# A change to a kernel

A Trainium2 kernel in Tile for eight cores. Each change is traced through the code before it is run; then its result is given, and at the end why.

## The inputs

From the reference program:

~~~python
kernel_name = 'mk_adaln_d1_jaxref_r4_8f7cc7'
_drawn_inputs = setup_float32
def setup_float32(seed: int=0):
    np.random.seed(seed)
    _w = jnp.asarray
    def _L0_attn_setup():
        import jax, jax.numpy as jnp
        import numpy as np
        import math
        DIM = 256
        H = 16
        DK = DIM // H
        SEG = 128
        NN = 2
        DIL = 4
        B, L = (2, 2048)
        def _attn(q, k, v):
            scores = jnp.einsum('bshqd,bshkd->bshqk', q, k) / math.sqrt(q.shape[-1])
            a = jax.nn.softmax(scores, axis=-1)
            return jnp.einsum('bshqk,bshkd->bshqd', a, v)
        key = jax.random.key(0)
        ks = jax.random.split(key, 9)
        scale = 1.0 / math.sqrt(DIM)
        def lin(k):
            return jax.random.normal(k, (DIM, DIM), jnp.float32) * scale
        return {'x': jax.random.normal(ks[0], (B, L, DIM), jnp.float32), 'Wq': lin(ks[1]), 'bq': jnp.zeros((DIM,), jnp.float32), 'Wk': lin(ks[2]), 'bk': jnp.zeros((DIM,), jnp.float32), 'Wv': lin(ks[3]), 'bv': jnp.zeros((DIM,), jnp.float32), 'Wo': lin(ks[4]), 'bo': jnp.zeros((DIM,), jnp.float32)}
    _L0_attn_in = _L0_attn_setup()
    def _L0_ffn_setup():
        import jax, jax.numpy as jnp
        import numpy as np
        B, N, D, E, R, K = (4, 512, 256, 8, 64, 2)
        key = jax.random.key(0)
        ks = jax.random.split(key, 5)
        scale = 0.02
        return {'x': jax.random.normal(ks[0], (B, N, D), dtype=jnp.float32), 'gate_w': jax.random.normal(ks[1], (D, E), dtype=jnp.float32) * scale, 'Wu': jax.random.normal(ks[2], (E, D, R), dtype=jnp.float32) * scale, 'Wv': jax.random.normal(ks[3], (E, D, R), dtype=jnp.float32) * scale, 'Wo': jax.random.normal(ks[4], (E, R, D), dtype=jnp.float32) * scale}
    _L0_ffn_in = _L0_ffn_setup()
    _L0_c = _w((lambda *s: np.random.randn(*s).astype(np.float32) * 0.05)(8, 256))
    _L0_wmod = _w((lambda *s: np.random.randn(*s).astype(np.float32) * 0.05)(256, 6 * 256) * 256 ** (-0.5))
    _d = {'L0_attn_x': _L0_attn_in['x'], 'L0_attn_Wq': _L0_attn_in['Wq'], 'L0_attn_bq': _L0_attn_in['bq'], 'L0_attn_Wk': _L0_attn_in['Wk'], 'L0_attn_bk': _L0_attn_in['bk'], 'L0_attn_Wv': _L0_attn_in['Wv'], 'L0_attn_bv': _L0_attn_in['bv'], 'L0_attn_Wo': _L0_attn_in['Wo'], 'L0_attn_bo': _L0_attn_in['bo'], 'L0_ffn_gate_w': _L0_ffn_in['gate_w'], 'L0_ffn_Wu': _L0_ffn_in['Wu'], 'L0_ffn_Wv': _L0_ffn_in['Wv'], 'L0_ffn_Wo': _L0_ffn_in['Wo'], 'L0_c': _L0_c, 'L0_wmod': _L0_wmod}
    _x0 = _d['L0_attn_x']
    _d['L0_attn_x'] = jax.random.normal(jax.random.fold_in(jax.random.key(0), 1), (8, 2048, 256), dtype=_x0.dtype)
    del _x0
    return _d
def setup_float32(seed=0):
    import zlib
    import numpy as np
    out = dict(_drawn_inputs(seed))
    spreads = {'L0_attn_bq': (0.0, 0.8),
     'L0_attn_bk': (0.0, 0.8),
     'L0_attn_bv': (0.0, 0.1),
     'L0_attn_bo': (0.0, 0.332)}
    factors = {'L0_ffn_gate_w': 8.0, 'L0_ffn_Wu': 8.0, 'L0_ffn_Wv': 8.0, 'L0_ffn_Wo': 8.0}
    for name, (base, spread) in spreads.items():
        noise = np.random.default_rng([zlib.crc32(name.encode()), seed]).standard_normal(out[name].shape)
        drawn = base * np.exp(spread * noise) if base else spread * noise
        out[name] = jnp.asarray(drawn.astype(out[name].dtype))
    for name, factor in factors.items():
        out[name] = (out[name] * factor).astype(out[name].dtype)
    return out
def setup_inputs():
    return {k: jnp.asarray(v).astype(jnp.bfloat16) for k, v in setup_float32(0).items()}
~~~

## The kernel

This version passes the check below.

~~~python
import ml_dtypes
import numpy as np
import concourse.bass as bass
from concourse import mybir
from concourse.libnrt import (
    PhysicalAddress,
    get_dma_mask_from_physical,
    logical_to_physical_core_id,
)
BF = mybir.dt.bfloat16
F32 = mybir.dt.float32
U32 = mybir.dt.uint32
ACT = mybir.ActivationFunctionType
ALU = mybir.AluOpType
AX = mybir.AxisListType
ENG = mybir.EngineType
ALL = ("core_a", "core_b", "hbm")
NSEG, NH, DK = 16, 16, 16
OFFS = (-2, 1, -1, 2)
EPS = 1e-5
CHUNKS = ((0, 4), (4, 4), (8, 4), (12, 1), (13, 3))
BATCH = {39: (0, 1), 57: (2, 3)}
X2B = 3
def input_shard_spec():
    return {
        "L0_attn_x": (ALL, None, None),
        "L0_c": (ALL, None),
    }
def kernel(tc, ins, outs):
    nc = tc.nc
    out = outs[0]
    x_d = ins["L0_attn_x"]
    V, S, G, T = nc.vector, nc.scalar, nc.gpsimd, nc.tensor
    bf = ml_dtypes.bfloat16
    sel_np = np.zeros((8, 4, 128), np.float32)
    for m in range(4):
        for e in range(2):
            sel_np[2 * m + e, m, 64 * e:64 * e + 64] = 1.0
    cst_np = np.zeros((128, 12), np.float32)
    p = np.arange(128)
    cst_np[:, 0] = (p // 16) % 2 == 0
    cst_np[:, 1] = (p // 16) % 2 == 1
    cst_np[:, 2] = EPS
    cst_np[:, 4:12] = np.arange(8)[None, :]
    idn = np.concatenate([np.eye(128), 0.25 * np.eye(128)], axis=1)
    ident_d = nc.inline_tensor(idn.astype(bf), "ident")
    sel_d = nc.inline_tensor(sel_np.astype(bf), "sel")
    cst_d = nc.inline_tensor(cst_np, "cst")
    import contextlib
    with contextlib.ExitStack() as ex:
        cp = ex.enter_context(tc.sbuf_pool(name="const", bufs=1))
        wk = ex.enter_context(tc.sbuf_pool(name="work", bufs=2))
        psS = ex.enter_context(tc.psum_pool(name="psS", bufs=4))
        psO = ex.enter_context(tc.psum_pool(name="psO", bufs=2))
        psM = ex.enter_context(tc.psum_pool(name="psM", bufs=2))
        rp = ex.enter_context(tc.tile_pool(name="rp", bufs=1, space=bass.MemoryType.DRAM))
        dr = ex.enter_context(tc.tile_pool(name="dr", bufs=2, space=bass.MemoryType.DRAM))
        def const(shape, dt, name):
            return cp.tile(shape, dt, name=name)
        x_sb = const([128, NSEG, 256], BF, "x_sb")
        c_col = const([128, 2], BF, "c_col")
        wmod = const([128, 2, 1536], BF, "wmod")
        wq = const([128, 2, 256], BF, "wq")
        wkk = const([128, 2, 256], BF, "wkk")
        wv = const([128, 2, 256], BF, "wv")
        wo = const([128, 2, 256], BF, "wo")
        bcols = const([128, 4, 2], BF, "bcols")
        bo_b = const([128, 256], BF, "bo_b")
        gw = const([128, 2, 8], BF, "gw")
        wu = const([128, 2, 8, 64], BF, "wu")
        wvf = const([128, 2, 8, 64], BF, "wvf")
        wof = const([128, 4, 256], BF, "wof")
        cst = const([128, 12], F32, "cst")
        idt = const([128, 2, 128], BF, "idt")
        sel = const([8, 4, 128], BF, "sel")
        ident, ident4 = idt[:, 0], idt[:, 1]
        mE, mO, epsc = cst[:, 0:1], cst[:, 1:2], cst[:, 2:3]
        iota8 = cst[:, 4:12]
        bq, bk, bv, bo_c = (bcols[:, i] for i in range(4))
        D = nc.sync.dma_start
        wmod_d = ins["L0_wmod"].rearrange("(k p) n -> p k n", p=128)
        def load_x(g):
            D(x_sb[:, g * 4:(g + 1) * 4, :],
              x_d[0, g * 512:(g + 1) * 512, :].rearrange("(t p) c -> p t c", p=128))
        def load_w(t, n):
            D(t[:], ins["L0_attn_" + n].rearrange("(k p) n -> p k n", p=128))
        S.dma_start(c_col[:], ins["L0_c"][0, :].rearrange("(k p) -> p k", p=128))
        S.dma_start(cst[:], cst_d[:])
        load_x(0)
        S.dma_start(wmod[:, :, 0:512], wmod_d[:, :, 0:512])
        D(idt[:], ident_d[:].rearrange("p (i q) -> p i q", i=2))
        S.preload_act_table_set("natural_log_exp_and_others")
        load_w(wkk, "Wk")
        for i, n in enumerate(("bq", "bk")):
            G.dma_start(bcols[:, i], ins["L0_attn_" + n].rearrange("(k p) -> p k", p=128))
        load_w(wq, "Wq")
        load_w(wv, "Wv")
        load_x(1)
        D(wmod[:, :, 512:1024], wmod_d[:, :, 512:1024])
        load_w(wo, "Wo")
        D(wmod[:, :, 1024:1536], wmod_d[:, :, 1024:1536])
        for i, n in enumerate(("bv", "bo")):
            G.dma_start(bcols[:, 2 + i], ins["L0_attn_" + n].rearrange("(k p) -> p k", p=128))
        D(bo_b[:], ins["L0_attn_bo"][:].partition_broadcast(128))
        D(gw[:], ins["L0_ffn_gate_w"].rearrange("(k p) n -> p k n", p=128))
        D(wof[:], ins["L0_ffn_Wo"].rearrange("(m e) r n -> (e r) m n", e=2))
        load_x(2)
        load_x(3)
        for k in range(2):
            D(wu[:, k], ins["L0_ffn_Wu"][:, k * 128:(k + 1) * 128, :].rearrange("e p r -> p e r"))
            D(wvf[:, k], ins["L0_ffn_Wv"][:, k * 128:(k + 1) * 128, :].rearrange("e p r -> p e r"))
        D(sel[:], sel_d[:])
        kT = const([128, 2, 2048], BF, "kT")
        kd = const([128, 2, 19, 2, 32], BF, "kd")
        qEO = const([128, 2, NSEG, 2, 128], BF, "qEO")
        v_sb = const([128, NSEG, NH, 17], BF, "v_sb")
        VD = const([128, NSEG, 4, NH * 17], BF, "VD")
        xT = const([128, NSEG, 2, 128], BF, "xT")
        VDh = VD.rearrange("p s g (h d) -> p s g h d", d=17)
        V.memset(kd[:, :, 0:3, 0], 0.0)
        V.memset(kd[:, :, 16:19, 1], 0.0)
        V.memset(v_sb[:, :, :, 16:17], 1.0)
        def zero_vd(eng, segs):
            for s in segs:
                eng.memset(VD[:, s], 0.0)
                for s_, g in ((0, 0), (0, 2), (1, 0), (14, 3), (15, 1), (15, 3)):
                    if s_ == s:
                        eng.memset(VDh[32 * g:32 * g + 32, s, g, :, 16:17], 1.0)
        zero_vd(V, range(6))
        wz = const([128, 512], BF, "wz")
        V.memset(wz[:], 0.0)
        pwz = psM.tile([128, 512], F32, name="pwz", tag="m")
        for _ in range(14):
            T.matmul(pwz[:], wz[:, 0:128], wz[:], start=True, stop=True)
        ec = const([128, 2], F32, "ec")
        rc = const([128, 2], F32, "rc")
        scf = const([128, 2], F32, "scf")
        schl = const([128, 2, 2], BF, "schl")
        schf = const([128, 2, 2], F32, "schf")
        mod = const([128, 12], F32, "mod")
        ca = const([128, 2], F32, "ca")
        cb = const([128, 2], F32, "cb")
        bqkf = const([128, 2, 2], F32, "bqkf")
        bqf, bkf = bqkf[:, 0], bqkf[:, 1]
        S.activation(ec[:], c_col[:], ACT.Exp, scale=-1.0)
        V.tensor_scalar(ec[:], ec[:], 1.0, None, ALU.add)
        V.reciprocal(rc[:], ec[:])
        V.tensor_tensor(scf[:], c_col[:], rc[:], ALU.mult)
        V.tensor_copy(schl[:, :, 0], scf[:])
        V.tensor_tensor(schl[:, :, 1], scf[:], schl[:, :, 0], ALU.subtract)
        def mod_cols(j0, j1):
            pm = psM.tile([128, 512], F32, name="pm", tag="m")
            for j in range(j0, j1):
                for k in range(2):
                    T.matmul(pm[:, 2 * (j - j0):2 * (j - j0) + 2], wmod[:, k, j * 128:(j + 1) * 128], schl[:, k],
                             start=k == 0, stop=k == 1)
            V.tensor_reduce(mod[:, j0:j1], pm[:, 0:2 * (j1 - j0)].rearrange("p (j i) -> p j i", i=2), AX.X, ALU.add)
        mod_cols(0, 4)
        sa, sb = mod[:, 0:2], mod[:, 6:8]
        V.tensor_scalar(ca[:], mod[:, 2:4], 1.0, None, ALU.add)
        def ln_scale(mv, n, name):
            ln = wk.tile([128, n], F32, name=name + "_ln")
            rs = wk.tile([128, n], F32, name=name + "_rs")
            nm = wk.tile([128, n], F32, name=name + "_nm")
            S.activation(ln[:], mv[:, :, 1], ACT.Ln, bias=epsc)
            S.activation(rs[:], ln[:], ACT.Exp, scale=-0.5)
            V.scalar_tensor_tensor(nm[:], mv[:, :, 0], -1.0, rs[:], ALU.mult, ALU.mult)
            return rs, nm
        def ln_apply(eng, src_of, n, mv, name):
            rs, nm = ln_scale(mv, n, name)
            xh = wk.tile([128, n, 256], BF, name=name + "_xh")
            for t in range(n):
                eng.tensor_scalar(xh[:, t], src_of(t), rs[:, t:t + 1], nm[:, t:t + 1], ALU.mult, ALU.add)
            return xh, rs
        def transpose_mod(xh, hT, ct, n, scale, bias, on_act=False):
            pt = psM.tile([128, n * 128], BF, name="pt", tag="m")
            for t in range(n):
                T.transpose(pt[:, t * 128:(t + 1) * 128], xh[:, t, ct * 128:(ct + 1) * 128], ident)
            if on_act:
                S.activation(hT[:, ct], pt[:], ACT.Identity, bias=bias[:, ct:ct + 1], scale=scale[:, ct:ct + 1])
            else:
                V.tensor_scalar(hT[:, ct], pt[:], scale[:, ct:ct + 1], bias[:, ct:ct + 1], ALU.mult, ALU.add)
        clk = dict(pe=0.0, act=0.0)
        def pe(cols):
            clk["pe"] += cols / 2.1
        def stats1(g):
            st = wk.tile([128, 4, 6], F32, name="st1")
            mv = wk.tile([128, 4, 2], F32, name="mv1")
            for t in range(4):
                V.bn_stats(st[:, t], x_sb[:, g * 4 + t])
                V.bn_aggr(mv[:, t], st[:, t])
            return mv
        def qkv(g):
            first = g == 0
            mv = stats1(g)
            if not first:
                zero_vd(G, range(4 * g + 2, min(4 * g + 6, NSEG)))
                yield 1500
            xh, _ = ln_apply(V if first else G, lambda t: x_sb[:, g * 4 + t], 4, mv, "l1")
            yield 4000
            hT = wk.tile([128, 2, 512], BF, name="l1_hT")
            for ct in range(2):
                transpose_mod(xh, hT, ct, 4, ca, sa, on_act=first and ct == 1)
                pe(512)
                yield 300 + 1500 * ct
            if first:
                V.tensor_copy(bqkf[:], bcols[:, 0:2])
            def k_part(ct):
                cs = slice(ct * 128, ct * 128 + 128)
                pk = psM.tile([128, 512], F32, name="pk", tag="m")
                for k in range(2):
                    T.matmul(pk[:], wkk[:, k, cs], hT[:, k], start=k == 0, stop=k == 1)
                pe(1024)
                sl = slice(g * 512, (g + 1) * 512)
                if first:
                    S.activation(kT[:, ct, sl], pk[:], ACT.Identity, bias=bkf[:, ct:ct + 1])
                else:
                    V.tensor_scalar(kT[:, ct, sl], pk[:], bkf[:, ct:ct + 1], None, ALU.add)
                src = kT[:, ct, sl].rearrange("p (n t) -> p n t", t=128)[:, :, 0:128:4]
                eng = V if first else G
                eng.tensor_copy(kd[:, ct, g * 4:g * 4 + 4, 1], src)
                eng.tensor_copy(kd[:, ct, g * 4 + 3:g * 4 + 7, 0], src)
            def q_part(ct):
                cs = slice(ct * 128, ct * 128 + 128)
                pq = psM.tile([128, 512], F32, name="pq", tag="m")
                for k in range(2):
                    T.matmul(pq[:], wq[:, k, cs], hT[:, k], start=k == 0, stop=k == 1)
                pe(1024)
                qt = wk.tile([128, 4, 128], BF, name="qt")
                V.tensor_scalar(qt[:], pq.rearrange("p (n t) -> p n t", t=128), bqf[:, ct:ct + 1], None, ALU.add)
                eng = V
                eng.tensor_scalar(qEO[:, ct, g * 4:g * 4 + 4, 0], qt[:], mE, None, ALU.mult)
                eng.tensor_scalar(qEO[:, ct, g * 4:g * 4 + 4, 1], qt[:], mO, None, ALU.mult)
            def v_part(t2):
                pv = psM.tile([128, 2, 256], F32, name="pv", tag="m")
                for t in range(2):
                    tt = t2 * 2 + t
                    for k in range(2):
                        T.matmul(pv[:, t], hT[:, k, tt * 128:(tt + 1) * 128], wv[:, k], start=k == 0, stop=k == 1)
                pe(1024)
                s0 = g * 4 + t2 * 2
                S.activation(v_sb[:, s0:s0 + 2, :, 0:16], pv.rearrange("p t (h d) -> p t h d", d=16), ACT.Identity)
                clk["act"] += 478
            k_part(0)
            yield 300
            q_part(0)
            done.add(("half", g))
            yield 300
            if not first:
                k_part(1)
                yield 300
                q_part(1)
                yield 300
            for t2 in range(2):
                v_part(t2)
                yield 300
            for gi, off in enumerate(OFFS):
                n0 = max(g * 4, off)
                n1 = min(g * 4 + 4, NSEG + off)
                D(VD[32 * gi:32 * gi + 32, n0 - off:n1 - off, gi, :],
                  v_sb[0:128:4, n0:n1].rearrange("p s h d -> p s (h d)"))
            done.add(("v", g))
            if first:
                yield 0
                k_part(1)
                yield 0
                q_part(1)
            done.add(g)
            yield 300
            for t2 in range(2):
                px = psM.tile([128, 2, 2, 128], BF, name="px", tag="m")
                for t in range(2):
                    for k in range(2):
                        T.transpose(px[:, t, k], x_sb[:, g * 4 + t2 * 2 + t, k * 128:(k + 1) * 128], ident)
                pe(512)
                s0 = g * 4 + t2 * 2
                S.activation(xT[:, s0:s0 + 2], px[:], ACT.Identity)
                clk["act"] += 478
                yield 300
        done = set()
        ones = const([128, 128], BF, "ones")
        onesf = const([128, 128], F32, "onesf")
        scb = const([128, 2, 2, 128], BF, "scb")
        bvb = const([128, 2, 128], BF, "bvb")
        bvf = const([128, 2, 2], F32, "bvf")
        gab = const([128, 512], F32, "gab")
        ga, gb = gab[:, 0:256], gab[:, 256:512]
        wo2 = const([128, 2, 272], BF, "wo2")
        wof2 = const([128, 4, 256], BF, "wof2")
        gbo = const([128, 256], F32, "gbo")
        brow = {nv: const([128, 256], F32, f"brow{nv}") for nv in (2, 3, 4)}
        gwf = const([128, 2, 8], F32, "gwf")
        G0 = const([128, 2, 8], F32, "G0")
        Gc = const([128, 2, 8], F32, "Gc")
        Gx = const([128, 2, 16], BF, "Gx")
        wo2T = const([128, 2, 2, 128], BF, "wo2T")
        WG = const([128, 2, 8], F32, "WG")
        gofs = const([128, 4, 16], F32, "gofs")
        def setup():
            G.memset(ones[:], 1.0)
            G.memset(onesf[:], 1.0)
            G.memset(gofs[:], 0.0)
            V.tensor_copy(schf[:], schl[:])
            for k in range(2):
                for i in range(2):
                    V.tensor_scalar(scb[:, k, i], ones[:], schf[:, k, i:i + 1], None, ALU.mult)
            mod_cols(4, 12)
            V.tensor_scalar(cb[:], mod[:, 8:10], 1.0, None, ALU.add)
            yield 1200
            for i, col in enumerate((512, 1280)):
                pg = psM.tile([128, 256], F32, name="pg", tag="m")
                for k in range(2):
                    for hl in range(2):
                        T.matmul(pg[:], scb[:, k, hl], wmod[:, k, col:col + 256],
                                 start=k == 0 and hl == 0, stop=k == 1 and hl == 1)
                g1 = wk.tile([128, 256], F32, name="g1", bufs=1)
                g2 = wk.tile([128, 256], F32, name="g2", bufs=1)
                g3 = wk.tile([128, 256], F32, name="g3", bufs=1)
                V.tensor_copy(g3[:], pg[:])
                G.tensor_scalar(g1[:], g3[:], 0.0, 2.0, ALU.is_ge, ALU.mult)
                V.tensor_scalar(g2[:], g3[:], 0.25, None, ALU.max)
                V.scalar_tensor_tensor(g2[:], g3[:], -1.0, g2[:], ALU.mult, ALU.max)
                V.scalar_tensor_tensor(gab[:, i * 256:i * 256 + 256], g1[:], 1.0, g2[:], ALU.subtract, ALU.mult)
                if i == 0:
                    for k in range(2):
                        V.tensor_tensor(wo2[:, k, 0:256], wo[:, k], ga, ALU.mult)
                    G.tensor_tensor(gbo[:], bo_b[:], ga, ALU.mult)
                else:
                    for m in range(4):
                        G.tensor_tensor(wof2[:, m], wof[:, m], gb, ALU.mult)
                pe(1024)
                yield 1200
            V.tensor_copy(bvf[:], bcols[:, 2:4])
            for k in range(2):
                V.tensor_scalar(bvb[:, k], ones[:], bvf[:, 0, k:k + 1], None, ALU.mult)
            pb = psM.tile([128, 256], F32, name="pb", tag="m")
            for k in range(2):
                T.matmul(pb[:], bvb[:, k], wo2[:, k, 0:256], start=k == 0, stop=k == 1)
            for nv in (2, 3, 4):
                V.scalar_tensor_tensor(brow[nv][:], pb[:], 1.0 + 0.25 * nv, gbo[:], ALU.mult, ALU.add)
            yield 1200
            G.tensor_copy(gwf[:], gw[:])
            for k in range(2):
                V.tensor_scalar(G0[:, k], gwf[:, k], cb[:, k:k + 1], None, ALU.mult)
            pc = psM.tile([128, 64], F32, name="pc", tag="m")
            for k in range(2):
                T.matmul(pc[:, 0:8], onesf[:], G0[:, k], start=k == 0, stop=k == 1)
            for k in range(2):
                V.scalar_tensor_tensor(Gc[:, k], pc[:, 0:8], -1.0 / 256, G0[:, k], ALU.mult, ALU.add)
            V.tensor_copy(Gx[:, :, 0:8], Gc[:])
            V.tensor_tensor(Gx[:, :, 8:16], Gc[:], Gx[:, :, 0:8], ALU.subtract)
            yield 1200
            pw2 = psM.tile([128, 2, 2, 128], BF, name="pw2", tag="m")
            for ka in range(2):
                for ko in range(2):
                    T.transpose(pw2[:, ko, ka], wo2[:, ka, ko * 128:(ko + 1) * 128], ident)
            V.tensor_copy(wo2T[:], pw2[:])
            yield 1200
            pwg = psM.tile([128, 2, 16], F32, name="pwg", tag="m")
            for ka in range(2):
                for ko in range(2):
                    T.matmul(pwg[:, ka], wo2T[:, ko, ka], Gx[:, ko], start=ko == 0, stop=ko == 1)
            V.tensor_reduce(WG[:], pwg.rearrange("p k (i e) -> p k e i", i=2), AX.X, ALU.add)
            V.tensor_copy(wo2[:, :, 256:264], WG[:])
            V.tensor_tensor(wo2[:, :, 264:272], WG[:], wo2[:, :, 256:264], ALU.subtract)
            gsg = wk.tile([128, 2], F32, name="gsg", bufs=1)
            gac = wk.tile([128, 2], F32, name="gac", bufs=1)
            V.tensor_scalar(gsg[:], mod[:, 4:6], 0.0, 2.0, ALU.is_ge, ALU.mult)
            V.tensor_scalar(gac[:], mod[:, 4:6], 0.25, None, ALU.max)
            V.scalar_tensor_tensor(gac[:], mod[:, 4:6], -1.0, gac[:], ALU.mult, ALU.max)
            V.scalar_tensor_tensor(gac[:], gsg[:], 1.0, gac[:], ALU.subtract, ALU.mult)
            yield 1200
            pbc = psM.tile([128, 64], F32, name="pbc", tag="m")
            for ko in range(2):
                for ka in range(2):
                    T.matmul(pbc[:, ko:ko + 1], wo[:, ka, ko * 128:(ko + 1) * 128], bv[:, ka:ka + 1],
                             start=ka == 0, stop=ka == 1)
            bcol = wk.tile([128, 4, 2], F32, name="bcol", bufs=1)
            for i, nv in enumerate((2, 3, 4)):
                V.scalar_tensor_tensor(bcol[:, i], pbc[:, 0:2], 1.0 + 0.25 * nv, bvf[:, 1], ALU.mult, ALU.add)
            G.tensor_tensor(bcol[:, 0:3], bcol[:, 0:3], gac.unsqueeze(1).to_broadcast([128, 3, 2]), ALU.mult)
            G.tensor_copy(bcol[:, 3], sb)
            bbc = wk.tile([128, 4, 2, 128], F32, name="bbc", bufs=1)
            for i in range(4):
                for k in range(2):
                    G.tensor_scalar(bbc[:, i, k], onesf[:], bcol[:, i, k:k + 1], None, ALU.mult)
            yield 6000
            pgc = psM.tile([128, 64], F32, name="pgc", tag="m")
            for i in range(4):
                for k in range(2):
                    T.matmul(pgc[:, i * 8:i * 8 + 8], bbc[:, i, k], (gwf if i == 3 else Gc)[:, k],
                             start=k == 0, stop=k == 1)
            V.tensor_copy(gofs[:, :, 0:8], pgc[:, 0:32].rearrange("p (i e) -> p i e", e=8))
            done.add("setup")
            yield 1200
        def scores(s, ct, rg):
            Sp = psS.tile([128, 2, 256], F32, name="Sp", tag="S")
            rows = slice(32 * rg, 32 * rg + 32)
            q = qEO[rows, ct, s].rearrange("p e t -> p (e t)")
            T.matmul(Sp[:, 0], kT[rows, ct, s * 128:(s + 1) * 128], q, start=True, stop=True)
            T.matmul(Sp[:, 1], kd[rows, ct, s + 1:s + 3].rearrange("p a b t -> p (a b t)"), q,
                     start=True, stop=True)
            return Sp
        def probs(Sp):
            P = wk.tile([128, 2, 2, 128], BF, name="P", bufs=6)
            S.activation(P.rearrange("p c e t -> p (c e t)"), Sp.rearrange("p c t -> p (c t)"), ACT.Exp, scale=0.25)
            return P
        def values(O, s, ct, half, r, P):
            for e in range(2):
                j = 2 * r + e
                h = ct * 8 + half * 4 + j
                T.matmul(O[:, j * 85:j * 85 + 17], P[:, 0, e], v_sb[:, s, h, :], start=True, stop=True)
                T.matmul(O[:, j * 85 + 17:j * 85 + 85], P[:, 1, e],
                         VD[:, s, :, h * 17:(h + 1) * 17], start=True, stop=True)
        def log_z(O):
            lz = wk.tile([128, 20], F32, name="lz", bufs=4)
            S.activation(lz[:], O[:, 0:340].rearrange("p (g d) -> p g d", d=17)[:, :, 16], ACT.Ln)
            return lz
        def normalize(O, lz, ct, half, On):
            rz = wk.tile([128, 20], F32, name="rz", bufs=4)
            S.activation(rz[:], lz[:], ACT.Exp, scale=-1.0)
            h0 = (ct * 8 + half * 4) * 16
            V.tensor_tensor(
                On[:, :, h0:h0 + 64].rearrange("p g (j d) -> p j g d", d=16),
                O[:, 0:340].rearrange("p (j g d) -> p j g d", j=4, d=17)[:, :, :, 0:16],
                rz.rearrange("p (j g) -> p j g", j=4).unsqueeze(3).to_broadcast([128, 4, 5, 16]),
                ALU.mult)
        def seg_post(s, On, ch):
            while "setup" not in done:
                yield 1000
            t = s - ch["s0"]
            nv = sum(0 <= s + o < NSEG for o in OFFS)
            xb = wk.tile([128, 256], F32, name="xb")
            G.tensor_tensor(xb[:], x_sb[:, s], brow[nv][:], ALU.add)
            pa = psM.tile([128, 2, 128], F32, name="pa", tag="m")
            aT = wk.tile([128, 2, 128], BF, name="aT")
            for ct in range(2):
                for gi in range(5):
                    T.matmul(pa[:, ct], On[:, gi, ct * 128:(ct + 1) * 128], ident if gi == 0 else ident4,
                             start=gi == 0, stop=gi == 4)
                pe(640)
                if ct == 0:
                    yield 200
            V.tensor_copy(aT[:], pa[:])
            yield 1500
            py = psM.tile([128, 272], F32, name="py", tag="m")
            for ct in range(2):
                T.matmul(py[:], aT[:, ct], wo2[:, ct], start=ct == 0, stop=False)
            for ct in range(2):
                T.matmul(py[:, 256:272], xT[:, s, ct], Gx[:, ct], start=False, stop=ct == 1)
            V.tensor_tensor(ch["x2"][:, t], py[:, 0:256], xb[:], ALU.add)
            V.tensor_tensor(ch["Lg"][:, t], py[:, 256:272], gofs[:, nv - 2], ALU.add)
            st = wk.tile([128, 6], F32, name="st2")
            V.bn_stats(st[:], ch["x2"][:, t])
            V.bn_aggr(ch["mv"][:, t], st[:])
            pe(600)
            yield 1500
            if t == ch["n"] - 1:
                yield from ffn_pre(ch)
                ch["ready"] = True
        def ffn_pre(ch):
            n, x2, last = ch["n"], ch["x2"], ch["last"]
            E = V if last else G
            yield 1200
            xh, rs = ln_apply(E, lambda t: x2[:, t], n, ch["mv"], "l2")
            Lg = ch["Lg"]
            L = wk.tile([128, n, 8], F32, name="L")
            E.tensor_tensor(L[:], Lg[:, :, 0:8], Lg[:, :, 8:16], ALU.add)
            E.tensor_tensor(L[:], L[:], rs.unsqueeze(2).to_broadcast([128, n, 8]), ALU.mult)
            E.tensor_tensor(L[:], L[:], gofs[:, 3:4, 0:8].to_broadcast([128, n, 8]), ALU.add)
            m8 = wk.tile([128, n, 8], F32, name="m8")
            i8 = wk.tile([128, n, 8], U32, name="i8")
            for t in range(n):
                V.max(m8[:, t], L[:, t])
                V.max_index(i8[:, t], m8[:, t], L[:, t])
            fi = wk.tile([128, n, 2], F32, name="fi")
            V.tensor_copy(fi[:], i8[:, :, 0:2])
            w01 = wk.tile([128, 2, n], F32, name="w01")
            dd = wk.tile([128, n], F32, name="dd")
            V.tensor_tensor(dd[:], m8[:, :, 1], m8[:, :, 0], ALU.subtract)
            if not last:
                yield 1200 + 900 * n
            hT = wk.tile([128, 2, n * 128], BF, name="l2_hT")
            ch["hT"] = hT
            for ct in range(2):
                transpose_mod(xh, hT, ct, n, cb, sb)
                pe(n * 128)
                yield 300
            S.activation(dd[:], dd[:], ACT.Exp)
            V.tensor_scalar(w01[:, 1], dd[:], 1.0, None, ALU.add)
            V.reciprocal(w01[:, 0], w01[:, 1])
            V.tensor_tensor(w01[:, 1], w01[:, 0], dd[:], ALU.mult)
            wsel = wk.tile([128, 2, n, 8], F32, name="wsel")
            for i in range(2):
                V.tensor_tensor(wsel[:, i], iota8.unsqueeze(1).to_broadcast([128, n, 8]),
                                fi[:, :, i:i + 1].to_broadcast([128, n, 8]), ALU.is_equal)
                E.tensor_tensor(wsel[:, i], wsel[:, i],
                                w01[:, i].unsqueeze(2).to_broadcast([128, n, 8]), ALU.mult)
            wg = wk.tile([128, n, 8], BF, name="wg")
            E.tensor_tensor(wg[:], wsel[:, 0], wsel[:, 1], ALU.add)
            if not last:
                yield 2500
            pw = psM.tile([8, n * 128], BF, name="pw", tag="m")
            for t in range(n):
                T.transpose(pw[:, t * 128:(t + 1) * 128], wg[:, t], ident)
            wT = wk.tile([8, n * 128], BF, name="wT")
            ch["wT"] = wT
            V.tensor_copy(wT[:], pw[:])
            if not last:
                wd = dr.tile([8, n * 128], BF, name="wd")
                D(wd[:], wT[:])
                wb = wk.tile([128, 4, n * 128], BF, name="wb")
                ch["wb"] = wb
                for e in range(2):
                    D(wb[e * 64:(e + 1) * 64],
                      wd.rearrange("(m e) t -> e m t", e=2)[e].partition_broadcast(64))
            pe(n * 128)
            yield 300
        def ffn_up(ch):
            n, hT, last = ch["n"], ch["hT"], ch["last"]
            N = n * 128
            sT = wk.tile([128, 4, N], BF, name="sT")
            ch["sT"] = sT
            for m in range(4):
                pu, pv = (psS.tile([128, 512], F32, name=nm, tag="S") for nm in ("pu", "pvf"))
                for pp, w in ((pu, wu), (pv, wvf)):
                    for k in range(2):
                        T.matmul(pp[:, 0:N], w[:, k, 2 * m:2 * m + 2].rearrange("p e r -> p (e r)"), hT[:, k],
                                 start=k == 0, stop=k == 1)
                su = wk.tile([128, N], BF, name="su")
                S.activation(su[:], pu[:, 0:N], ACT.Silu)
                sv = wk.tile([128, N], BF, name="sv", bufs=4)
                V.tensor_tensor(sv[:], pv[:, 0:N], su[:], ALU.mult)
                if last:
                    pwb = psM.tile([128, N], F32, name="pwb", tag="m")
                    T.matmul(pwb[:], sel[:, m], ch["wT"][:], start=True, stop=True)
                    V.tensor_tensor(sT[:, m], sv[:], pwb[:], ALU.mult)
                else:
                    (V if m % 2 else G).tensor_tensor(sT[:, m], sv[:], ch["wb"][:, m], ALU.mult)
                pe(4 * N)
                clk["act"] += 478
        def ffn_down(ch):
            n, x2 = ch["n"], ch["x2"]
            ot = wk.tile([128, n, 256], BF, name="ot")
            for t0 in range(0, n, 2):
                w = min(2, n - t0)
                po = psM.tile([128, 2, 256], F32, name="po", tag="m")
                for t in range(w):
                    for m in range(4):
                        T.matmul(po[:, t], ch["sT"][:, m, (t0 + t) * 128:(t0 + t + 1) * 128], wof2[:, m],
                                 start=m == 0, stop=m == 3)
                    pe(1024)
                    if t == 0 and w == 2:
                        yield 200
                V.tensor_tensor(ot[:, t0:t0 + w], po[:, 0:w], x2[:, t0:t0 + w], ALU.add)
                yield 300
            send(ch, ot)
            yield 300
        def out_view(b0, b1, s0, n):
            return out[b0:b1, s0 * 128:(s0 + n) * 128, :].rearrange("b (t p) c -> p b t c", p=128)
        def send(ch, ot):
            s0, n = ch["s0"], ch["n"]
            rs = cc.sems[ch["i"]]
            rv = ch["recv"]
            for arm in tc.SwitchCoreId([ENG.Pool], n=128):
                r = arm.logical % 8
                me = int(arm) % 128
                root_l = arm.logical - r
                root = logical_to_physical_core_id(root_l, arm.node_id_4, trn_type="TRN2")
                if r == 0:
                    total = 0
                    for q in range(1, 8):
                        src = logical_to_physical_core_id(root_l + q, arm.node_id_4, trn_type="TRN2")
                        total += bin(get_dma_mask_from_physical(src, root)).count("1")
                    cc.wait_inc(rs, total, acquire=[rv[:]])
                    G.dma_start(out_view(0, 1, s0, n), ot[:].unsqueeze(1))
                    G.dma_start(out[1:8, s0 * 128:(s0 + n) * 128, :], rv[1:8])
                else:
                    pa = PhysicalAddress.from_phys(root, node_id=arm.node_id_4)
                    cc.remote_dma(
                        rv[r].rearrange("(t p) c -> p t c", p=128), ot[:],
                        remote_sem=rs, pid=pa.pnc, routing_id=pa.rid,
                        dma_engine_mask=get_dma_mask_from_physical(me, root))
        CH = []
        for i, (s0, n) in enumerate(CHUNKS):
            CH.append(dict(i=i, s0=s0, n=n, last=i == len(CHUNKS) - 1, ready=False,
                           recv=rp.tile([8, n * 128, 256], BF, name=f"recv{i}"),
                           Lg=const([128, n, 16], F32, f"Lg{i}"),
                           mv=const([128, n, 2], F32, f"mv2_{i}")))
        by_seg = {c["s0"] + t: c for c in CH for t in range(c["n"])}
        cc = ex.enter_context(tc.collective(replica_groups=[list(range(8))],
                                            shared_outs=[c["recv"][:] for c in CH], sems=len(CH)))
        cc.wait_entry_barrier(synchronizes=[c["recv"][:] for c in CH])
        ex.enter_context(tc.manual_schedule(engines={ENG.Activation, ENG.PE}))
        tasks = []
        def add(gen, first=False):
            tasks.insert(0 if first else len(tasks), [clk["pe"], gen])
        def step(now=None):
            for tk in list(tasks):
                if now is None or tk[0] <= now:
                    try:
                        d = next(tk[1])
                        tk[0] = clk["pe"] + d
                        return True
                    except StopIteration:
                        tasks.remove(tk)
            return False
        def fill(until):
            while clk["pe"] < until:
                if not step(clk["pe"]):
                    clk["pe"] += 50
        def drain(until=lambda: not tasks):
            for _ in range(2000):
                if until():
                    return
                if not step(clk["pe"]):
                    clk["pe"] += 50
            raise RuntimeError("the task list made no progress")
        def run(gen):
            for _ in gen:
                pass
        q0 = qkv(0)
        while ("half", 0) not in done:
            next(q0)
        UNITS = [(s, ct, half) for s in range(NSEG) for ct in range(2) for half in range(2)]
        Sps = {}
        def do_scores(u):
            s, ct, half = UNITS[u]
            if ct == 1 and s == 0:
                drain(lambda: 0 in done)
            if s % 4 == 2 and s < 14:
                drain(lambda: s // 4 + 1 in done)
            Sps[u] = [scores(s, ct, 2 * half + r) for r in range(2)]
            pe(650)
            clk["s"] = clk["pe"]
        do_scores(0)
        clk["act"] = clk["pe"] + 300
        add(q0)
        add(setup())
        add(qkv(1))
        On = {}
        pend = None
        for u, (s, ct, half) in enumerate(UNITS):
            if (ct, half) == (0, 0):
                On[s] = wk.tile([128, 5, 256], BF, name="On", bufs=3)
                if s == by_seg[s]["s0"]:
                    by_seg[s]["x2"] = wk.tile([128, by_seg[s]["n"], 256], F32, name="x2", bufs=X2B)
                if s in (3, 7):
                    add(qkv(s // 4 + 2))
            clk["act"] = max(clk["act"], clk["s"] + 100)
            Pa = probs(Sps[u][0])
            clk["act"] += 478
            a_done = clk["act"]
            if pend is not None:
                ps, pct, ph, pO, pP = pend
                values(pO, ps, pct, ph, 1, pP)
                lz = log_z(pO)
                clk["act"] += 68
            Pc = probs(Sps[u][1])
            clk["act"] += 478
            if pend is not None:
                normalize(pO, lz, pct, ph, On[ps])
                clk["act"] += 110
                if (pct, ph) == (1, 1):
                    add(seg_post(ps, On.pop(ps), by_seg[ps]), first=True)
                    tasks[0][0] += 1500
            if u in BATCH:
                chs = [CH[i] for i in BATCH[u]]
                drain(lambda: all(c["ready"] for c in chs))
                S.preload_act_table_set("silu_and_others")
                clk["act"] = max(clk["act"], clk["pe"]) + 1283
                for c in chs:
                    ffn_up(c)
                S.preload_act_table_set("natural_log_exp_and_others")
                clk["act"] = max(clk["act"], clk["pe"]) + 1283
                for c in chs:
                    add(ffn_down(c), first=True)
                    tasks[0][0] += 3500
            if u + 1 < len(UNITS):
                do_scores(u + 1)
            fill(a_done + 100)
            if u == 0:
                drain(lambda: ("v", 0) in done)
            Ot = psO.tile([128, 512], F32, name="O", tag="O")
            values(Ot, s, ct, half, 0, Pa)
            pe(640)
            pend = (s, ct, half, Ot, Pc)
            fill(clk["act"] + 50)
        ps, pct, ph, pO, pP = pend
        values(pO, ps, pct, ph, 1, pP)
        normalize(pO, log_z(pO), pct, ph, On[ps])
        add(seg_post(ps, On.pop(ps), by_seg[ps]), first=True)
        drain(lambda: CH[-1]["ready"])
        S.preload_act_table_set("silu_and_others")
        ffn_up(CH[-1])
        add(ffn_down(CH[-1]))
        drain()
~~~

## The check

Each version is built for the chip and then run in the instruction-level simulator with its race detector on. The run must end, and the outputs must be finite and agree with the reference within bounds. A version can fail by a data race, a semaphore race, a deadlock, NaN or inf, wrong values, a read of memory that it has not written, or a refusal by the build. The simulator fills memory that was never written with NaN and refuses most reads of bytes that still belong to an earlier tile. Tile gives a tile its slot at its first write; tiles of one tag take their slots in the order in which the code first writes them, while other ready work may be reordered; a deadlock over slots is found when the kernel is built.

## Change 1, to the kernel above

~~~diff
--- before.py
+++ after.py
@@ -77,6 +77,11 @@
         mE, mO, epsc = cst[:, 0:1], cst[:, 1:2], cst[:, 2:3]
         iota8 = cst[:, 4:12]
         bq, bk, bv, bo_c = (bcols[:, i] for i in range(4))
+        wz = const([128, 512], BF, "wz")
+        G.memset(wz[:], 0.0)
+        pwz = psM.tile([128, 512], F32, name="pwz", tag="m")
+        for _ in range(9):
+            T.matmul(pwz[:], wz[:, 0:128], wz[:], start=True, stop=True)
         D = nc.sync.dma_start
         wmod_d = ins["L0_wmod"].rearrange("(k p) n -> p k n", p=128)
         def load_x(g):
@@ -92,7 +97,7 @@
         S.preload_act_table_set("natural_log_exp_and_others")
         load_w(wkk, "Wk")
         for i, n in enumerate(("bq", "bk")):
-            G.dma_start(bcols[:, i], ins["L0_attn_" + n].rearrange("(k p) -> p k", p=128))
+            S.dma_start(bcols[:, i], ins["L0_attn_" + n].rearrange("(k p) -> p k", p=128))
         load_w(wq, "Wq")
         load_w(wv, "Wv")
         load_x(1)
@@ -100,7 +105,7 @@
         load_w(wo, "Wo")
         D(wmod[:, :, 1024:1536], wmod_d[:, :, 1024:1536])
         for i, n in enumerate(("bv", "bo")):
-            G.dma_start(bcols[:, 2 + i], ins["L0_attn_" + n].rearrange("(k p) -> p k", p=128))
+            D(bcols[:, 2 + i], ins["L0_attn_" + n].rearrange("(k p) -> p k", p=128))
         D(bo_b[:], ins["L0_attn_bo"][:].partition_broadcast(128))
         D(gw[:], ins["L0_ffn_gate_w"].rearrange("(k p) n -> p k n", p=128))
         D(wof[:], ins["L0_ffn_Wo"].rearrange("(m e) r n -> (e r) m n", e=2))
@@ -127,11 +132,6 @@
                     if s_ == s:
                         eng.memset(VDh[32 * g:32 * g + 32, s, g, :, 16:17], 1.0)
         zero_vd(V, range(6))
-        wz = const([128, 512], BF, "wz")
-        V.memset(wz[:], 0.0)
-        pwz = psM.tile([128, 512], F32, name="pwz", tag="m")
-        for _ in range(14):
-            T.matmul(pwz[:], wz[:, 0:128], wz[:], start=True, stop=True)
         ec = const([128, 2], F32, "ec")
         rc = const([128, 2], F32, "rc")
         scf = const([128, 2], F32, "scf")
@@ -202,6 +202,8 @@
             for ct in range(2):
                 transpose_mod(xh, hT, ct, 4, ca, sa, on_act=first and ct == 1)
                 pe(512)
+                if ct == 1:
+                    done.add(("t", g))
                 yield 300 + 1500 * ct
             if first:
                 V.tensor_copy(bqkf[:], bcols[:, 0:2])
@@ -257,8 +259,8 @@
             for gi, off in enumerate(OFFS):
                 n0 = max(g * 4, off)
                 n1 = min(g * 4 + 4, NSEG + off)
-                D(VD[32 * gi:32 * gi + 32, n0 - off:n1 - off, gi, :],
-                  v_sb[0:128:4, n0:n1].rearrange("p s h d -> p s (h d)"))
+                (S if first and gi % 2 else nc.sync).dma_start(VD[32 * gi:32 * gi + 32, n0 - off:n1 - off, gi, :],
+                                                             v_sb[0:128:4, n0:n1].rearrange("p s h d -> p s (h d)"))
             done.add(("v", g))
             if first:
                 yield 0
@@ -383,7 +385,7 @@
             bbc = wk.tile([128, 4, 2, 128], F32, name="bbc", bufs=1)
             for i in range(4):
                 for k in range(2):
-                    G.tensor_scalar(bbc[:, i, k], onesf[:], bcol[:, i, k:k + 1], None, ALU.mult)
+                    V.tensor_scalar(bbc[:, i, k], onesf[:], bcol[:, i, k:k + 1], None, ALU.mult)
             yield 6000
             pgc = psM.tile([128, 64], F32, name="pgc", tag="m")
             for i in range(4):
@@ -619,7 +621,12 @@
         def run(gen):
             for _ in gen:
                 pass
-        q0 = qkv(0)
+        q0, q1 = qkv(0), qkv(1)
+        next(q0)
+        next(q0)
+        next(q0)
+        next(q1)
+        next(q1)
         while ("half", 0) not in done:
             next(q0)
         UNITS = [(s, ct, half) for s in range(NSEG) for ct in range(2) for half in range(2)]
@@ -635,9 +642,11 @@
             clk["s"] = clk["pe"]
         do_scores(0)
         clk["act"] = clk["pe"] + 300
+        while ("v", 0) not in done:
+            next(q0)
         add(q0)
+        add(q1)
         add(setup())
-        add(qkv(1))
         On = {}
         pend = None
         for u, (s, ct, half) in enumerate(UNITS):
@@ -680,7 +689,7 @@
                 do_scores(u + 1)
             fill(a_done + 100)
             if u == 0:
-                drain(lambda: ("v", 0) in done)
+                drain(lambda: ("t", 1) in done)
             Ot = psO.tile([128, 512], F32, name="O", tag="O")
             values(Ot, s, ct, half, 0, Pa)
             pe(640)
~~~

### Trace

1. The diff, hunk by hunk.
- `wz` and `pwz` (const pool; psM tag "m") move to the top, with the memset on G and 9 matmuls instead of 14.
- The bq/bk loads go to the ACT queue and bv/bo to sync, into `bcols`.
- The old `wz` block is removed.
- `done.add(("t", g))` follows the second transpose.
- The first group's VD DMAs for gi 1 and 3 go to ACT.
- The `bbc` products move from G to V.
- `q1` is advanced twice early.
- The `("v", 0)` loop runs before `add(q0)`, and the task order becomes q0, q1, setup.
- The drain at u = 0 waits for `("t", 1)`.

2. `wz`: `const`, psM, G and T all exist at the new place. `G.memset(wz[:], 0.0)` writes all 128x512 before the first read. `pwz` takes one bank of tag "m" with 128x512 fp32, 2 KiB, as before. Nothing reads it. This closes.

3. `bcols`: columns 0 and 1 are written by the two S DMAs before `V.tensor_copy(bqkf[:], bcols[:, 0:2])`, and columns 2 and 3 by D before `bvf`. They are plain bf16 copies with no cast, and the Trainium skill's DMA page permits those from SP and ACT. `c_col` has the same shape of pattern on S. No fault here.

4. VD from ACT: gi=1, off=1 gives n0=1, n1=4, so VD[32:64, 0:3, 1]. gi=3, off=2 gives VD[96:128, 0:2, 3]. Both lie in segments 0..5, zeroed earlier by `zero_vd(V, range(6))`. The early q1 step zeroes segments 6..9 on G, and q0 writes only up to segment 5 (off=-2: 2:6). There is no overlap, and tracked accesses order each DMA after its memset.

5. `bbc` on V: fp32 SBUF input, [128,1] fp32 scalar, fp32 SBUF output. Legal. Early `next(q1)` calls: st1, mv1, l1_ln, l1_rs, l1_nm and l1_xh each have two slots, for q0 and q1. q2 comes only at s=3, when q0's are dead. This closes too.

6. The task order remains. Which tile outlives its slots if setup finishes later? `seg_post` begins with `while "setup" not in done: yield 1000`, so On[0] is not read before setup ends. `On` has `bufs=3`, so On[3] needs a slot that On[0], On[1] or On[2] frees. Its first write is `normalize` of unit 12, emitted in iteration 13. PE and ACT are under `manual_schedule`, so PE order is code order. The task clock must be run.

7. Clock start, with pe in ns (cols/2.1): q0 up to half is 3072 cols, 1463; scores give 1772, act = 2072. The v loop adds 2048 cols: pe 2748, act 3028. All three tasks are ready at 2748.
- u=0: act ends 3984. q0 runs k_part(1) and q_part(1), pe about 4033. In the drain q1 runs its first transpose, setup its first stage (next at about 5476), then q0's px, then q1's second transpose. pe is about 5168 after the values.
- u=2: q0's last px runs at about 6093. Setup's gate stage i=0 runs at about 6642 and becomes ready again at 8330. q1 then runs k_part(0).

8. From here q1 stands ahead of setup, and `step` takes the first ready task.
- u=3: q_part(0), pe about 8721.
- u=4: k_part(1), 9824.
- u=5: q_part(1), 10927.
- u=6: v_part, 12030.

Each fill ends after that single 488 ns step, so setup, ready since 8330, is passed over. In u=7, `do_scores(8)` has s=2 and drains for `1 in done`. Only there does stage i=1 run, ending at about 12518, ready again at 13718.

9. The rest of setup, even if every stage runs the instant it is ready: pb 13718, pc 14918, pw2 16118, pwg 17318, pbc 18518. The last then yields 6000, so `done.add("setup")` cannot come before about 24518. Following the actual fills, pb runs near 15024, and the end is near 25.8 µs.

10. Unit times: act is about 15906 at the start of u=9 (each unit is 1134, with the v and px additions of 478 included). Then u=12 starts near 19308, u=13 near 20442, u=14 near 21576. In u=14 the fill stops near 22154 and `Ot` of unit 14 is written. No drain lies between: the next s%4==2 request is s=6, issued at u=23. Setup is therefore at least 2.3 µs short at u=14, more than the rounding of these sums.

11. Does the previous order meet the deadline? There setup stands before q1. Its stages start at roughly 2 to 3 µs and are not passed over by q1, so pbc falls near 12 µs and the end near 18 to 19 µs, against about 21.8 µs for unit 14. That leaves room for On[0] to be read first, so the mechanism agrees with the passing kernel.

12. Follow the new order into the slots. psO has two slots: O12, O13, then O14 in O12's slot.
- values(14) on PE waits for O12's last reader, `normalize` of unit 12.
- That V instruction writes On[3] and waits for a slot of On[0], On[1] or On[2].
- Each of these is released by the `pa` matmuls of its own seg_post. These are emitted on PE after setup is done, near u=17, later than values(14) in the fixed PE order.

PE waits for V and V waits for PE. V may be reordered freely, but the dependency through On[3] stays. This is a closed cycle.

13. Could one of these seg_post tasks be emitted earlier by another path? Its only exit is `"setup" in done`, set after the pgc stage. None exists.

14. Weighing: moved loads, memsets, the V products and VD writes hold. The cycle through `On` (3 slots), psO (2 slots) and the fixed PE order follows from the Python clock alone, so it is met on every schedule. The forecast is a deadlock over slots, found while the kernel is built.

Verdict before the run: it deadlocks (chance of passing: 7 in 100).

### Result

The version deadlocked.

~~~text
concourse.bass_interp.DeadlockException: Deadlock detected!
Tile xb_1134 (needed by I-1135, InstTensorTensor from kernel.py::436) is waiting for a slot of tag 'xb' (without tag= or offset=, a tile's tag is its name) of pool 'work' (bufs=2); all of that tag's slots are held by xb_1055, xb_1069.
Tile On_821 (needed by I-892, InstTensorTensor from kernel.py::425) is waiting for a slot of tag 'On' (without tag= or offset=, a tile's tag is its name) of pool 'work' (bufs=3); all of that tag's slots are held by On_347, On_530, On_673.
Tile O_934 (needed by I-935, InstMatmult from kernel.py::414) is waiting for a slot of tag 'O' (without tag= or offset=, a tile's tag is its name) of pool 'psO' (bufs=2); all of that tag's slots are held by O_875, O_899.
If the tiles on a line above must be live at the same time, raise bufs= for their tag or give some of them another tag.
Core 0, ins I-936, InstMatmult from kernel.py::415 deadlocked waiting for instruction I-935, InstMatmult from kernel.py::414 to start in instruction I-936
Core 0, ins I-937, InstMatmult from kernel.py::414 deadlocked waiting for instruction I-936, InstMatmult from kernel.py::415 to start in instruction I-937
Core 0, ins I-937, InstMatmult from kernel.py::414 deadlocked waiting for instruction I-935, InstMatmult from kernel.py::414 to start in instruction I-937
Core 0, ins I-938, InstMatmult from kernel.py::415 deadlocked waiting for instruction I-936, InstMatmult from kernel.py::415 to start in instruction I-938
Core 0, ins I-938, InstMatmult from kernel.py::415 deadlocked waiting for instruction I-937, InstMatmult from kernel.py::414 to start in instruction I-938
Core 0, ins I-941, InstMatmult from kernel.py::414 deadlocked waiting for instruction I-936, InstMatmult from kernel.py::415 to start in instruction I-941
Core 0, ins I-941, InstMatmult from kernel.py::414 deadlocked waiting for instruction I-935, InstMatmult from kernel.py::414 to start in instruction I-941
[cut]
~~~

## Trying a fix

Steps 8 to 12 found it: On_821 finds On_347, On_530 and On_673 in three slots, and O_934 on PE waits behind O_875 and O_899. Setup must precede `add(q1)`; its `yield 6000`, sized for `bbc` on G, leaves too little room after the longer start.

~~~diff
--- before.py
+++ after.py
@@ -387,5 +387,5 @@
                 for k in range(2):
                     V.tensor_scalar(bbc[:, i, k], onesf[:], bcol[:, i, k:k + 1], None, ALU.mult)
-            yield 6000
+            yield 2500
             pgc = psM.tile([128, 64], F32, name="pgc", tag="m")
             for i in range(4):
@@ -646,6 +646,6 @@
             next(q0)
         add(q0)
+        add(setup())
         add(q1)
-        add(setup())
         On = {}
         pend = None
~~~

By the task clock `pbc` now comes near 16.6 µs and setup ends near 19.2 µs. The first `seg_post` wakes at most about 1 µs later, before unit 14 near 22.9 µs, so `On` frees in time. With 6000 the end would fall near 22.6 µs, too close. `pgc` may stall PE on `bbc`, but needs no later PE work. No space is added. A hidden second fault in the early q1 order is the remaining risk. Chance of passing: 84 in 100.

The patched version passed the check.

The patched version passed, though it was not run on a chip. The run confirms that setup emitted earlier lets the `On` slots free in time. It cures the fault for the check, adds no wait, and gives up the place of q1 ahead of setup and part of the pause before `pgc`; the early `next(q1)` calls stay. A recount of the task clock corrects the forecast's figures: `pbc` comes near 17.5 µs, setup ends near 20.1 µs, and `Ot` of unit 14 is written no earlier than about 22.7 µs. With 6000 kept, setup would end near 23.6 µs, after that point and not just close to it. The two hunks were not run apart, so the need for the second rests on this count. That 6000 was "sized for `bbc` on G" is an inference.

## Why change 1 failed

The rule comes from the code and the message: a slot is freed only when every access to its tile is done, so under `manual_schedule` the accesses that run on PE must be emitted before any PE instruction whose own wait leads back to that slot. Before the change `add(setup())` stood ahead of `add(qkv(1))`, and `step` takes the first ready task, so setup was not passed over for q1; the drain for `1 in done` in u=7 also held unit 14 back, and the `pa` matmuls came in time.

On a chip. The build stops while the instructions are being ordered, so no program exists and nothing reaches a chip.

The trace in hindsight. The forecast was right. Steps 8 to 10 and 12 decided it and hold: setup is passed over from about 8330, and its earliest end, 24518, falls after unit 14 near 21576. Step 9's "near 25.8 µs" is an estimate without a printed sum, and the lower bound does not need it. Step 11's times for the previous order are false, though its conclusion stands. There q0 passes setup over at first, so `pbc` falls near 15.0 µs and the end near 21.0 µs. The drain for `1 in done` in u=7 also waits for a q1 that was not advanced early, until about 19 µs, which puts unit 14 near 27 µs and not near 21.8 µs. The passing run agrees that the emission time of setup decides the case, but its two hunks together do not tell how much the task order alone supplies.

To carry over. When a change reorders or delays cooperative tasks under a fixed engine order, recompute when the gating task finishes and compare it with the unit that first needs a slot its consumers must free; here `"setup"` against the fourth `On` tile and the two psO slots.
